# A change to a kernel

A Trainium2 kernel in Tile for eight cores. Each change is traced through the code before it is run; then its result is given, and at the end why.

## The inputs

From the reference program:

~~~python
kernel_name = 'mk_seq_postln_d1_jaxref_r4_2bd950'
~~~

The reference program's inputs, by name, type and shape, before any split over the cores:

~~~text
L0_attn_x: bfloat16 [2, 2048, 256]
L0_attn_time_decay: bfloat16 [256]
L0_attn_time_first: bfloat16 [256]
L0_attn_time_mix_k: bfloat16 [1, 1, 256]
L0_attn_time_mix_v: bfloat16 [1, 1, 256]
L0_attn_time_mix_r: bfloat16 [1, 1, 256]
L0_attn_Wk: bfloat16 [256, 256]
L0_attn_Wv: bfloat16 [256, 256]
L0_attn_Wr: bfloat16 [256, 256]
L0_attn_Wo: bfloat16 [256, 256]
L0_ffn_W1: bfloat16 [8, 256, 1024]
L0_ffn_b1: bfloat16 [8, 1024]
L0_ffn_W2: bfloat16 [8, 1024, 256]
L0_ffn_b2: bfloat16 [8, 256]
L0_ffn_Wg: bfloat16 [256, 8]
L0_ffn_bg: bfloat16 [8]
~~~

## The kernel

This version passes the check below.

~~~python
import numpy as np
import concourse.bass as bass
from concourse import mybir
from concourse.kernels.custom_comms.operand import get_peer_info
from concourse.libnrt import ArmIdentity
BF = mybir.dt.bfloat16
FP = mybir.dt.float32
HF = mybir.dt.float16
I32 = mybir.dt.int32
U32 = mybir.dt.uint32
ALU = mybir.AluOpType
ACT = mybir.ActivationFunctionType
ENG = mybir.EngineType
X = mybir.AxisListType.X
P = 128
T = 512
NT = 4
C = 256
E = 8
F = 1024
NEG = -1.0e30
FLOOR = -1.0e20
WARM = 7
ORDER = [0, 2, 4, 6, 1, 3, 5, 7]
def input_shard_spec():
    return {}
def _rank_table():
    tab = np.zeros((8, 32), np.float32)
    for r in range(8):
        b, q = divmod(r, 4)
        tab[r, 0] = 0.0 if q == 0 else 1.0
        for s in range(8):
            bs, qs = divmod(s, 4)
            if bs == b and qs < q:
                tab[r, 1 + s] = 512.0 * (q - 1 - qs)
                tab[r, 9 + s] = 0.0
            else:
                tab[r, 1 + s] = 0.0
                tab[r, 9 + s] = NEG
    return tab
def _to_rank0(arm):
    by_logical = {ArmIdentity(k, n=128).logical: ArmIdentity(k, n=128).pa for k in range(128)}
    rank = arm.logical % 8
    return rank, get_peer_info(arm.pa, by_logical[arm.logical - rank])
def kernel(tc, ins, outs):
    nc = tc.nc
    out = outs[0][:, :, :].flatten_outer_dims()
    x = ins["L0_attn_x"][:, :, :].flatten_outer_dims()
    tab = nc.inline_tensor(_rank_table(), name="rank_table")
    with (
        tc.sbuf_pool(name="const", bufs=1) as cp,
        tc.sbuf_pool(name="rot", bufs=2) as rp,
        tc.psum_pool(name="ps", bufs=2) as pp,
        tc.manual_schedule(),
    ):
        _body(tc, nc, ins, out, x, tab, cp, rp, pp)
def _body(tc, nc, ins, out, x, tab, cp, rp, pp):
    V, S, G, PE, Q = nc.vector, nc.scalar, nc.gpsimd, nc.tensor, nc.sync
    groups = [list(range(8))]
    def bank(tag, shape, dt=FP, bufs=2):
        return pp.tile(shape, dt, tag=tag, bufs=bufs, name="bank_" + tag)
    def sb(name, shape, dt=FP, tag=None):
        return cp.tile(shape, dt, name=name, tag=tag or name)
    xs = sb("xs", [P, NT, C], BF)
    prow = sb("prow", [6, P], BF)
    prow2 = sb("prow2", [6, P], BF)
    rt = sb("rt", [P, 32])
    wsb = {n: sb("w" + n, [P, 2, C], BF) for n in ("Wk", "Wv", "Wr", "Wo")}
    pid = Q.partition_id()
    S.preload_act_table_set("exp_and_others")
    for n in ("k", "v", "r", "o"):
        S.dma_start(wsb["W" + n][:], ins["L0_attn_W" + n][:, :].rearrange("(o p) c -> p o c", p=P))
    idf = sb("idf", [P, P])
    G.memset(idf[:], 0.0)
    G.affine_select(out=idf[:], in_=idf[:], compare_op=ALU.not_equal, fill=1.0, base=0, pattern=[[-1, P]], channel_multiplier=1)
    for j, n in enumerate(("k", "v", "r")):
        G.dma_start(prow[2 * j : 2 * j + 2, :], ins["L0_attn_time_mix_" + n][:, :, :].flatten().rearrange("(o p) -> o p", p=P))
    G.dma_start(prow2[0:2, :], ins["L0_attn_time_decay"][:].rearrange("(o p) -> o p", p=P))
    G.dma_start(prow2[2:4, :], ins["L0_attn_time_first"][:].rearrange("(o p) -> o p", p=P))
    Q.dma_start(xs[:], x[bass.ds(pid * T, T), :].rearrange("(i p) c -> p i c", p=P))
    Q.dma_start(prow2[4:6, :], x[bass.ds((pid * T + 4095) % 4096, 1), :].rearrange("a (o p) -> (a o) p", p=P))
    Q.dma_start(rt[:], tab[bass.ds(pid, 1), :].partition_broadcast(P))
    wg = sb("wg", [P, 2, E], BF)
    Q.dma_start(wg[:], ins["L0_ffn_Wg"][:, :].rearrange("(o p) e -> p o e", p=P))
    bgr = sb("bgr", [1, E], BF)
    Q.dma_start(bgr[:], ins["L0_ffn_bg"][:].unsqueeze(0))
    brow = sb("brow", [80, P], BF)
    Q.dma_start(brow[0:64, :], ins["L0_ffn_b1"][:, :].rearrange("e (f p) -> (e f) p", p=P))
    Q.dma_start(brow[64:80, :], ins["L0_ffn_b2"][:, :].rearrange("e (f p) -> (e f) p", p=P))
    w1, w2 = {}, {}
    for e in ORDER:
        w1[e] = sb(f"w1_{e}", [P, 2, F], BF)
        w2[e] = sb(f"w2_{e}", [P, 8, C], BF)
    def load_expert(e):
        Q.dma_start(w1[e][:], ins["L0_ffn_W1"][e, :, :].rearrange("(o p) f -> p o f", p=P))
        Q.dma_start(w2[e][:], ins["L0_ffn_W2"][e, :, :].rearrange("(o p) d -> p o d", p=P))
    load_expert(ORDER[0])
    load_expert(ORDER[1])
    wz = sb("wz", [P, T], BF)
    V.memset(wz[:], 0.0)
    idb = sb("idb", [P, P], BF)
    V.tensor_copy(idb[:], idf[:])
    nidb = sb("nidb", [P, P], BF)
    V.tensor_scalar_mul(nidb[:], idf[:], -1.0)
    ones = sb("ones", [P, P], BF)
    V.memset(ones[:], 1.0)
    eps = sb("eps", [P, 1])
    V.memset(eps[:], 1.0e-5)
    iot = sb("iot", [P, 1024], HF)
    G.iota(iot[:], pattern=[[1, 1024]], base=1, channel_multiplier=0, allow_small_or_imprecise_dtypes=True)
    utri = sb("utri", [P, P], BF)
    G.memset(utri[:], 1.0)
    G.affine_select(out=utri[:], in_=utri[:], compare_op=ALU.is_gt, fill=0.0, base=0, pattern=[[1, P]], channel_multiplier=-1)
    tokid = sb("tokid", [P, NT])
    G.iota(tokid[:], pattern=[[128, NT]], base=1, channel_multiplier=1, allow_small_or_imprecise_dtypes=True)
    io0 = sb("io0", [P, P], HF)
    G.iota(io0[:], pattern=[[1, P]], base=-127, channel_multiplier=0, allow_small_or_imprecise_dtypes=True)
    io128 = sb("io128", [P, 9])
    G.iota(io128[:], pattern=[[128, 9]], base=1, channel_multiplier=0, allow_small_or_imprecise_dtypes=True)
    iota8 = sb("iota8", [P, E])
    G.iota(iota8[:], pattern=[[1, E]], base=0, channel_multiplier=0, allow_small_or_imprecise_dtypes=True)
    every = [sb(f"every{i}", [P, 7, C], BF) for i in range(NT)]
    xr = sb("xr", [P, 2, C + E], BF)
    zr = sb("zr", [P, 2, C + E], BF)
    G.memset(xr[:], 0.0)
    for ct in range(2):
        G.tensor_copy(xr[:, ct, ct * P : (ct + 1) * P], idb[:])
    G.tensor_copy(xr[:, :, C : C + E], wg[:])
    sta = sb("sta", [48, P])
    str_ = sb("str_", [6, P])
    cc = tc.collective(replica_groups=groups, shared_outs=[sta[:]], sems=1)
    c1 = cc.__enter__()
    warm = bank("k", [P, T])
    for _ in range(WARM):
        PE.matmul(warm[:], lhsT=wz[:, 0:P], rhs=wz[:], start=True, stop=True)
    wA, wB, wps = {}, {}, {}
    def w_transpose(n, tag):
        wps[n] = [bank(tag, [P, C], BF) for ct in range(2)]
        for ct in range(2):
            for dt in range(2):
                PE.transpose(wps[n][ct][:, dt * P : (dt + 1) * P], wsb[n][:, dt, ct * P : (ct + 1) * P], idb[:])
        if n != "Wo":
            wA[n] = sb("wA" + n, [P, 2, C], BF)
            wB[n] = sb("wB" + n, [P, 2, C], BF)
    par = sb("par", [P, 6])
    om = sb("om", [P, 6])
    def w_mix(n, dve=(1,)):
        j = "kvr".index(n[1])
        for ct in range(2):
            m = 2 * j + ct
            for w, f in ((wA[n], par), (wB[n], om)):
                if ct in dve:
                    V.tensor_scalar_mul(w[:, ct, :], wps[n][ct][:], f[:, m : m + 1])
                else:
                    S.activation(w[:, ct, :], wps[n][ct][:], ACT.Copy, scale=f[:, m : m + 1])
    w_transpose("Wk", "m")
    pt = bank("a", [P, 6], BF)
    PE.transpose(pt[:], prow[:], idb[0:6, 0:6])
    V.tensor_copy(par[:], pt[:])
    V.tensor_scalar(om[:], par[:], -1.0, 1.0, ALU.mult, ALU.add)
    w_mix("Wk")
    xT = sb("xT", [P, 2, T + 2], BF)
    xps = []
    for ct in range(2):
        ps = bank("e", [P, T], BF)
        for i in range(NT):
            PE.transpose(ps[:, i * P : (i + 1) * P], xs[:, i, ct * P : (ct + 1) * P], idb[:])
        xps.append(ps)
    V.tensor_copy(xT[:, 0, 1 : T + 1], xps[0][:])
    S.copy(xT[:, 1, 1 : T + 1], xps[1][:])
    pt2 = bank("a", [P, 6], BF)
    PE.transpose(pt2[:], prow2[:], idb[0:6, 0:6])
    par2 = sb("par2", [P, 6])
    V.tensor_copy(par2[:], pt2[:])
    V.tensor_scalar_mul(xT[:, :, 0], par2[:, 4:6], rt[:, 0:1])
    wdec = sb("wdec", [P, 2])
    S.activation(wdec[:], par2[:, 0:2], ACT.Exp)
    V.tensor_scalar_mul(wdec[:], wdec[:], -1.0)
    wend = sb("wend", [P, 2])
    V.tensor_scalar_mul(wend[:], wdec[:], float(T))
    ramp = [sb(f"ramp{ct}", [P, T], tag=f"ramp{ct}") for ct in range(2)]
    S.activation(ramp[0][:], iot[:, 0:T], ACT.Copy, scale=wdec[:, 0:1])
    w_transpose("Wv", "m")
    w_mix("Wv")
    S.activation(ramp[1][:], iot[:, 0:T], ACT.Copy, scale=wdec[:, 1:2])
    u = par2[:, 2:4]
    ucl = sb("ucl", [P, 2])
    V.tensor_scalar(ucl[:], u, -1.0, 40.0, ALU.mult, ALU.add)
    cw = sb("cw", [P, 2, E])
    oo = sb("oo", [P, 2, E + 1])
    V.memset(oo[:, :, E : E + 1], FLOOR)
    for ct in range(2):
        V.scalar_tensor_tensor(cw[:, ct, :], rt[:, 1:9], wdec[:, ct : ct + 1], rt[:, 9:17], ALU.mult, ALU.add)
    def project(n, dt, tag, stop=True):
        ps = bank(tag, [P, T])
        ds = slice(dt * P, (dt + 1) * P)
        for ct in range(2):
            PE.matmul(ps[:], lhsT=wA[n][:, ct, ds], rhs=xT[:, ct, 1 : T + 1], start=ct == 0, stop=False)
            PE.matmul(ps[:], lhsT=wB[n][:, ct, ds], rhs=xT[:, ct, 0:T], start=False, stop=stop and ct == 1)
        return ps
    kps = [project("Wk", 0, "k"), project("Wk", 1, "k")]
    vps = [project("Wv", 0, "a")]
    w_transpose("Wr", "m")
    vps.append(project("Wv", 1, "a"))
    st = sb("st", [P, 2, 3])
    top = sb("top", [P, 2])
    no = sb("no", [P, 2])
    g = [sb(f"g{ct}", [P, T], tag=f"g{ct}") for ct in range(2)]
    ge = [sb(f"ge{ct}", [P, T], BF, tag=f"ge{ct}") for ct in range(2)]
    gv = sb("gv", [P, T], BF)
    v = [sb(f"v{ct}", [P, T], BF) for ct in range(2)]
    for ct in range(2):
        V.tensor_tensor_reduce(g[ct][:], kps[ct][:], ramp[ct][:], 1.0, NEG, ALU.subtract, ALU.max, top[:, ct : ct + 1])
        V.tensor_scalar_mul(no[:, ct : ct + 1], top[:, ct : ct + 1], -1.0)
    V.tensor_tensor(st[:, :, 0], top[:], wend[:], ALU.add)
    for ct in range(2):
        S.activation(ge[ct][:], g[ct][:], ACT.Exp, bias=no[:, ct : ct + 1], accum_out=st[:, ct, 1:2])
        S.copy(v[ct][:], vps[ct][:])
    w_mix("Wr")
    for ct in range(2):
        V.scalar_tensor_tensor(gv[:], ge[ct][:], 1.0, v[ct][:], ALU.mult, ALU.mult, accum_out=st[:, ct, 2:3])
    kbs = [project("Wk", 0, "a", stop=False)]
    stp = bank("m", [6, P])
    PE.transpose(stp[:], st[:].rearrange("p a b -> p (a b)"), idf[:])
    V.tensor_copy(str_[:], stp[:])
    inc = c1.remote_dma_broadcast_einops(sta[:], str_[:], remote_sem=c1.sems[0], repeat="R q c -> S (R q) c")
    c1.wait_inc(c1.sems[0], inc, acquire=[sta[:]])
    cc.__exit__(None, None, None)
    yst = [sb(f"yst{j}", [P, 2, T], BF) for j in range(2)]
    oL = [sb(f"oL{ct}", [P, T]) for ct in range(2)]
    th = []
    for ct in range(2):
        V.tensor_tensor_scan(oL[ct][:], wdec[:, ct : ct + 1].to_broadcast([P, T]), kps[ct][:], NEG, ALU.add, ALU.max)
    for ct in range(2):
        rps = project("Wr", ct, "m")
        t_ = sb(f"th{ct}", [P, T], BF)
        S.activation(t_[:], rps[:], ACT.Tanh, scale=0.5)
        G.tensor_scalar(t_[:], t_[:], 1.0, 1.0, ALU.add, ALU.mult)
        th.append(t_)
    kes = [project("Wk", 0, "e", stop=False)]
    S.preload_act_table_set("natural_log_exp_and_others")
    mark = sb("mark", [1, 8])
    Q.dma_start(mark[:], sta[0:1, 0:8])
    for e in ORDER[2:]:
        load_expert(e)
    sp = bank("m", [P, 48])
    PE.transpose(sp[:], sta[:], idf[0:48, 0:48])
    spv = sp[:].rearrange("p (r c k) -> p c r k", r=8, c=2)
    wps["Wo"] = bank("m", [P, 2, C], BF)
    for ct in range(2):
        for dt in range(2):
            PE.transpose(wps["Wo"][:, ct, dt * P : (dt + 1) * P], wsb["Wo"][:, dt, ct * P : (ct + 1) * P], idb[:])
    kbs.append(project("Wk", 1, "a", stop=False))
    ob = sb("ob", [P, 2, T + 2], BF)
    V.tensor_tensor(oo[:, :, 0:E], cw[:], spv[:, :, :, 0], ALU.add)
    V.reduce_max(ob[:, :, 0], oo[:], axis=X)
    for ct in range(2):
        V.scalar_tensor_tensor(ob[:, ct, 1 : T + 1], ramp[ct][:], ob[:, ct, 0:1], oL[ct][:], ALU.add, ALU.max)
        if ct == 0:
            V.tensor_tensor(oo[:], oo[:], ob[:, :, 0:1].to_broadcast([P, 2, E + 1]), ALU.subtract)
            S.activation(oo[:], oo[:], ACT.Exp)
            S.activation(zr[:, :, 0:C], wps["Wo"][:], ACT.Copy, scale=0.5)
    pq = sb("pq", [P, 2, 2, E])
    for k in range(2):
        V.tensor_tensor(pq[:, k, :, :], oo[:, :, 0:E], spv[:, :, :, 1 + k], ALU.mult)
    pq0 = sb("pq0", [P, 2, 2])
    V.reduce_sum(pq0[:], pq[:], axis=X)
    a2p = []
    for ct in range(2):
        if ct == 1:
            kes.append(project("Wk", 1, "e", stop=False))
        cur, nxt = ob[:, ct, 0:T], ob[:, ct, 1 : T + 1]
        ap_ = bank("k", [P, T])
        PE.matmul(kbs[ct][:], lhsT=nidb[:], rhs=nxt, start=False, stop=True)
        PE.matmul(ap_[:], lhsT=idb[:], rhs=cur, start=True, stop=False)
        PE.matmul(ap_[:], lhsT=nidb[:], rhs=nxt, start=False, stop=True)
        PE.matmul(kes[ct][:], lhsT=nidb[:], rhs=cur, start=False, stop=True)
        a2p.append(ap_)
    a2 = [sb(f"a2{ct}", [P, T], tag=f"g{ct}") for ct in range(2)]
    b2 = [sb(f"b2{ct}", [P, T], BF) for ct in range(2)]
    ee = [sb(f"ee{ct}", [P, T], BF, tag=f"ge{ct}") for ct in range(2)]
    bv = [sb(f"bv{ct}", [P, T], BF) for ct in range(2)]
    ev = [sb(f"ev{ct}", [P, T], BF) for ct in range(2)]
    qp = [sb(f"qp{ct}", [P, 2, T + 2], BF) for ct in range(2)]
    den = [sb(f"den{ct}", [P, T], BF) for ct in range(2)]
    lden = [sb(f"lden{ct}", [P, T], tag=f"ramp{ct}") for ct in range(2)]
    rec = [sb(f"rec{ct}", [P, T], BF) for ct in range(2)]
    thr = [sb(f"thr{ct}", [P, T], BF) for ct in range(2)]
    num = [sb(f"num{ct}", [P, T], BF) for ct in range(2)]
    z = [sb(f"z{ct}", [P, T], BF) for ct in range(2)]
    def scan(ct, k, add):
        V.tensor_tensor_scan(qp[ct][:, k, 1 : T + 1], a2[ct][:], add[:], pq0[:, k, ct : ct + 1], ALU.mult, ALU.add)
    for ct in range(2):
        G.tensor_copy(qp[ct][:, :, 0], pq0[:, :, ct])
        S.activation(b2[ct][:], kbs[ct][:], ACT.Exp)
        S.activation(a2[ct][:], a2p[ct][:], ACT.Exp, bias=wdec[:, ct : ct + 1])
        V.tensor_scalar(kes[ct][:, 0:1], kes[ct][:, 0:1], ucl[:, ct : ct + 1], None, ALU.min)
        S.activation(ee[ct][:], kes[ct][:], ACT.Exp, bias=u[:, ct : ct + 1])
        if ct == 0:
            wot = sb("wot", [P, 2, C], BF)
            S.activation(wot[:], wsb["Wo"][:], ACT.Copy, scale=0.5)
            V.tensor_tensor(bv[0][:], b2[0][:], v[0][:], ALU.mult)
            scan(0, 0, b2[0])
            V.tensor_scalar_min(ee[0][:], ee[0][:], 1.0e18)
            G.tensor_tensor(ev[0][:], ee[0][:], v[0][:], ALU.mult)
            V.tensor_tensor(den[0][:], qp[0][:, 0, 0:T], ee[0][:], ALU.add)
            scan(0, 1, bv[0])
    G.tensor_tensor(bv[1][:], b2[1][:], v[1][:], ALU.mult)
    wogp = bank("m", [P, 2, E])
    for ct in range(2):
        for dt in range(2):
            PE.matmul(wogp[:, ct, :], lhsT=wot[:, dt, ct * P : (ct + 1) * P], rhs=wg[:, dt, :], start=dt == 0, stop=dt == 1)
    S.copy(zr[:, :, C : C + E], wogp[:])
    gp = bank("m", [P, 2, E])
    for dt in range(2):
        PE.matmul(gp[:, 0, :], lhsT=ones[:], rhs=wg[:, dt, :], start=dt == 0, stop=dt == 1)
    PE.matmul(gp[:, 1, :], lhsT=ones[0:1, :], rhs=bgr[:], start=True, stop=True)
    gsb = sb("gsb", [P, 2, E])
    S.activation(gsb[:, 0, :], gp[:, 0, :], ACT.Copy, scale=-1.0)
    S.copy(gsb[:, 1, :], gp[:, 1, :])
    bt = bank("m", [P, 80], BF)
    PE.transpose(bt[:], brow[:], idb[0:80, 0:80])
    bias = sb("bias", [P, 80])
    S.copy(bias[:], bt[:])
    def warm(k, rhs=None):
        ps = bank("e", [P, T])
        for _ in range(k):
            PE.matmul(ps[:], lhsT=wz[:, 0:P], rhs=wz[:] if rhs is None else rhs, start=True, stop=True)
    aps = []
    for i in range(NT):
        ps = bank("mk"[i % 2], [P, C + E])
        for ct in range(2):
            PE.matmul(ps[:], lhsT=xT[:, ct, 1 + i * P : 1 + (i + 1) * P], rhs=xr[:, ct, :], start=ct == 0, stop=False)
        aps.append(ps)
    warm(7)
    S.activation(lden[0][:], den[0][:], ACT.Ln)
    S.activation(rec[0][:], lden[0][:], ACT.Exp, scale=-1.0)
    scan(1, 0, b2[1])
    V.tensor_scalar_min(ee[1][:], ee[1][:], 1.0e18)
    V.tensor_tensor(den[1][:], qp[1][:, 0, 0:T], ee[1][:], ALU.add)
    S.activation(lden[1][:], den[1][:], ACT.Ln)
    S.activation(rec[1][:], lden[1][:], ACT.Exp, scale=-1.0)
    G.tensor_tensor(num[0][:], qp[0][:, 1, 0:T], ev[0][:], ALU.add)
    G.tensor_tensor(ev[1][:], ee[1][:], v[1][:], ALU.mult)
    G.tensor_tensor(thr[0][:], th[0][:], rec[0][:], ALU.mult)
    scan(1, 1, bv[1])
    V.tensor_tensor(num[1][:], qp[1][:, 1, 0:T], ev[1][:], ALU.add)
    V.tensor_tensor(thr[1][:], th[1][:], rec[1][:], ALU.mult)
    V.tensor_tensor(z[1][:], num[1][:], thr[1][:], ALU.mult)
    V.tensor_tensor(z[0][:], num[0][:], thr[0][:], ALU.mult)
    for t_ in (*yst, *every):
        G.memset(t_[:], 0.0)
    x1 = sb("x1", [P, NT, C], BF)
    mv = sb("mv", [P, NT, 2])
    rstd = sb("rstd", [P, NT])
    nmr = sb("nmr", [P, NT])
    for dt in (1, 0):
        for i in range(NT):
            PE.matmul(aps[i][:], lhsT=z[dt][:, i * P : (i + 1) * P], rhs=zr[:, dt, :], start=False, stop=dt == 0)
    warm(14)
    def bc_t(a, n=NT):
        return a.unsqueeze(2).to_broadcast([P, n, E])
    def bc_e(a, n=NT):
        return a.unsqueeze(1).to_broadcast([P, n, E])
    lg = sb("lg", [P, NT, E])
    tmp = sb("tmp", [P, NT, E])
    mx = sb("mx", [P, NT, E])
    ix = sb("ix", [P, NT, E], U32)
    bst = sb("bst", [P, NT, 6])
    for i in range(NT):
        V.bn_stats(bst[:, i, :], aps[i][:, 0:C])
    for i in range(NT):
        V.bn_aggr(mv[:, i, :], bst[:, i, :])
    S.activation(rstd[:], mv[:, :, 1], ACT.Ln, bias=eps[:])
    S.activation(rstd[:], rstd[:], ACT.Exp, scale=-0.5)
    for i in range(NT):
        V.scalar_tensor_tensor(lg[:, i, :], gsb[:, 0, :], mv[:, i, 0:1], aps[i][:, C : C + E], ALU.mult, ALU.add)
    V.scalar_tensor_tensor(nmr[:], mv[:, :, 0], -1.0, rstd[:], ALU.mult, ALU.mult)
    V.tensor_tensor(lg[:], lg[:], bc_t(rstd[:]), ALU.mult)
    V.tensor_tensor(lg[:], lg[:], bc_e(gsb[:, 1, :]), ALU.add)
    for i in range(NT):
        S.activation(x1[:, i, :], aps[i][:, 0:C], ACT.Identity, scale=rstd[:, i : i + 1], bias=nmr[:, i : i + 1])
    S.preload_act_table_set("gelu_and_others")
    for i in range(NT):
        V.max(mx[:, i, :], lg[:, i, :])
    for i in range(NT):
        V.max_index(ix[:, i, :], mx[:, i, :], lg[:, i, :])
    oh = sb("oh", [P, 2, NT, E])
    for k in range(2):
        V.tensor_tensor(oh[:, k, :, :], bc_e(iota8[:]), bc_t(ix[:, :, k]), ALU.is_equal)
    mask = sb("mask", [P, NT, E], BF)
    V.tensor_tensor(mask[:], oh[:, 0, :, :], oh[:, 1, :, :], ALU.add)
    cntp = bank("a", [P, E])
    for i in range(NT):
        PE.matmul(cntp[:], lhsT=ones[:], rhs=mask[:, i, :], start=i == 0, stop=i == NT - 1)
    posp = bank("a", [P, NT, E])
    for i in range(NT):
        for j in range(i):
            PE.matmul(posp[:, i, :], lhsT=ones[:], rhs=mask[:, j, :], start=j == 0, stop=False)
        PE.matmul(posp[:, i, :], lhsT=utri[:], rhs=mask[:, i, :], start=i == 0, stop=True)
    warm(3)
    cnti = sb("cnti", [1, E], I32)
    V.tensor_scalar_max(cnti[:], cntp[0:1, :], 1.0)
    lpos = sb("lpos", [P, NT, E])
    V.scalar_tensor_tensor(lpos[:], posp[:], 1.0, mask[:], ALU.add, ALU.mult)
    ds_ = {}
    def one_hot(n):
        ds_[n] = d = rp.tile([P, NT, T], BF, name="d")
        for i in range(NT):
            V.tensor_scalar(d[:, i, :].shape_from_register(shp["dve", ORDER[n]]), iot[:, 0:T].shape_from_register(shp["dve", ORDER[n]]), lpos[:, i, ORDER[n] : ORDER[n] + 1], None, ALU.is_equal)
    skip = "a count of at most 512 tokens, clamped to 1 from below"
    _, cv = nc.values_load_multi_w_load_instructions(cnti[0:1, :], engines=[ENG.PE, ENG.Activation, ENG.DVE], min_val=1, max_val=512, skip_runtime_bounds_check_because=skip)
    shp = {}
    def shapes(n):
        e = ORDER[n]
        for eng, nm in ((PE, "pe"), (S, "act"), (V, "dve")):
            r_ = eng.shape_register(e)
            eng.move_shape([r_], [[(1, cv[e])]])
            shp[nm, e] = r_
    xgs = {}
    def gather(n, h):
        e = ORDER[n]
        if h == 0:
            xgs[n] = rp.tile([P, 2, T], BF, name="xg")
        ps = bank("m", [P, T])
        for i in range(NT):
            PE.matmul(ps[:].shape_from_register(shp["pe", e]), lhsT=x1[:, i, h * P : (h + 1) * P], rhs=ds_[n][:, i, :].shape_from_register(shp["pe", e]), start=i == 0, stop=i == NT - 1)
        if n == 0 and h == 1:
            S.activation(xgs[n][:, h, :].shape_from_register(shp["act", e]), ps[:].shape_from_register(shp["act", e]), ACT.Copy)
        else:
            V.tensor_copy(xgs[n][:, h, :].shape_from_register(shp["dve", e]), ps[:].shape_from_register(shp["dve", e]))
    shapes(0)
    one_hot(0)
    gather(0, 0)
    gather(0, 1)
    warm(2)
    shapes(1)
    one_hot(1)
    cnts = sb("cnts", [P, E])
    incl = sb("incl", [P, E])
    sto = sb("sto", [P, E])
    sti = sb("sti", [1, E], I32)
    gpos = sb("gpos", [P, NT, E])
    gk = sb("gk", [P, 2, NT])
    gm = sb("gm", [P, 2, NT])
    wk = sb("wk", [P, 2, NT])
    ge8 = sb("ge8", [P, 8, 9])
    bh = sb("bh", [P, 2, NT, 8])
    tg = sb("tg", [P, 2, NT, E])
    tw = sb("tw", [P, 2, NT, 8, 2], HF)
    by_order = dict(two=2)
    V.tensor_copy(cnts[:].rearrange("p (two a) -> p two a", **by_order), cntp[:].rearrange("p (a two) -> p two a", **by_order))
    V.tensor_tensor_scan(incl[:], ones[:, 0:E], cnts[:], 0.0, ALU.mult, ALU.add)
    V.tensor_tensor(sto[:].rearrange("p (a two) -> p two a", **by_order), incl[:].rearrange("p (two a) -> p two a", **by_order), cnts[:].rearrange("p (two a) -> p two a", **by_order), ALU.subtract)
    V.tensor_copy(sti[:], sto[0:1, :])
    skip = "a prefix sum of the 1024 choices"
    _, sv = nc.values_load_multi_w_load_instructions(sti[0:1, :], engines=[ENG.Pool], min_val=0, max_val=1024, skip_runtime_bounds_check_because=skip)
    _, svl = nc.values_load_multi_w_load_instructions(sti[0:1, 7:8], engines=[ENG.DVE], min_val=0, max_val=1024, skip_runtime_bounds_check_because=skip)
    dg = sb("dg", [P, 2, NT, P], HF)
    tws = sb("tws", [P, 8, 2])
    dT = sb("dT", [P, 8, T], BF)
    def slots_a():
        V.tensor_tensor(gpos[:], lpos[:], bc_e(sto[:]), ALU.add)
        for k in range(2):
            V.tensor_tensor(tmp[:], gpos[:], oh[:, k, :, :], ALU.mult)
            V.reduce_sum(gk[:, k, :], tmp[:], axis=X)
    def slots_a():
        G.tensor_tensor(wk[:, 1, :], mx[:, :, 1], mx[:, :, 0], ALU.subtract)
        G.tensor_tensor(gpos[:], lpos[:], bc_e(sto[:]), ALU.add)
        for k in range(2):
            G.tensor_tensor(tg[:, k, :, :], gpos[:], oh[:, k, :, :], ALU.mult)
    def slots_b():
        V.reduce_sum(gk[:], tg[:], axis=X)
        V.tensor_tensor(ge8[:], gk[:].rearrange("p k i -> p (k i)").unsqueeze(2).to_broadcast([P, 8, 9]), io128[:].unsqueeze(1).to_broadcast([P, 8, 9]), ALU.is_ge)
        V.reduce_sum(gm[:].rearrange("p k i -> p (k i)"), ge8[:], axis=X)
        V.scalar_tensor_tensor(gm[:], gm[:], -128.0, gk[:], ALU.mult, ALU.add)
        S.activation(wk[:, 1, :], wk[:, 1, :], ACT.Tanh, scale=0.5)
        G.tensor_scalar(wk[:, 0, :], wk[:, 1, :], -0.5, 0.5, ALU.mult, ALU.add)
        G.tensor_scalar(wk[:, 1, :], wk[:, 1, :], 0.5, 0.5, ALU.mult, ALU.add)
        G.tensor_tensor(bh[:].rearrange("p k i b -> p (k i) b"), ge8[:, :, 0:8], ge8[:, :, 1:9], ALU.subtract)
        for k in range(2):
            G.tensor_tensor(tw[:, k, :, :, 0], bh[:, k, :, :], tokid[:].unsqueeze(2).to_broadcast([P, NT, 8]), ALU.mult)
            G.tensor_tensor(tw[:, k, :, :, 1], bh[:, k, :, :], wk[:, k, :].unsqueeze(2).to_broadcast([P, NT, 8]), ALU.mult)
    def slots_e(k, i):
        V.tensor_scalar(dg[:, k, i, :], io0[:], gm[:, k, i : i + 1], None, ALU.is_equal)
    def slots_c():
        twp = bank("m", [P, 8, 2])
        for k in range(2):
            for i in range(NT):
                PE.matmul(twp[:], lhsT=dg[:, k, i, :], rhs=tw[:, k, i, :, :], start=k == 0 and i == 0, stop=k == 1 and i == NT - 1)
        V.tensor_copy(tws[:], twp[:])
    def slots_d(b):
        V.tensor_scalar(dT[:, b, :], iot[:, 0:T], tws[:, b, 0:1], tws[:, b, 1:2], ALU.is_equal, ALU.mult)
    extra = {n: [] for n in range(E)}
    extra[0] = [slots_a]
    extra[1] = [slots_b, lambda: [slots_e(0, i) for i in range(NT)], lambda: [slots_e(1, i) for i in range(NT)]]
    extra[2] = [lambda: None, slots_c]
    for b in range(8):
        extra[3 + b // 2].append(lambda b=b: slots_d(b))
    ys = sb("ys", [P, 2, 1024 + T], BF)
    cc = tc.collective(replica_groups=groups, shared_outs=[t[:] for t in every], sems=NT)
    c2 = cc.__enter__()
    yp, a = {}, {}
    def mm1(n, f):
        e = ORDER[n]
        if f == 0:
            yp[n] = [bank("ae"[n % 2], [P, T]) for h in range(2)]
        hp = bank("kkm"[(8 * n + f + 1) % 3], [P, T])
        for h in range(2):
            PE.matmul(hp[:].shape_from_register(shp["pe", e]), lhsT=w1[e][:, h, f * P : (f + 1) * P], rhs=xgs[n][:, h, :].shape_from_register(shp["pe", e]), start=h == 0, stop=h == 1)
        a[n, f] = t_ = rp.tile([P, T], BF, tag="a", bufs=6, name="a")
        S.activation(t_[:].shape_from_register(shp["act", e]), hp[:].shape_from_register(shp["act", e]), ACT.Gelu if e % 2 == 0 else ACT.Silu, bias=bias[:, e * 8 + f : e * 8 + f + 1])
    def mm2(n, f):
        e = ORDER[n]
        for h in range(2):
            PE.matmul(yp[n][h][:].shape_from_register(shp["pe", e]), lhsT=w2[e][:, f, h * P : (h + 1) * P], rhs=a[n, f][:].shape_from_register(shp["pe", e]), start=f == 0, stop=f == 7)
    def y_out(n):
        e = ORDER[n]
        yt_ = yst[n % 2]
        for h in range(2):
            V.tensor_scalar(yt_[:, h, :].shape_from_register(shp["dve", e]), yp[n][h][:].shape_from_register(shp["dve", e]), bias[:, 64 + 2 * e + h : 65 + 2 * e + h], None, ALU.add)
        if n < E - 1:
            G.tensor_copy(ys[:, :, bass.ds(sv[e], T)], yt_[:])
        else:
            V.tensor_copy(ys[:, :, bass.ds(svl[0], T)], yt_[:])
    LAG = 2
    for s in range(8 * E + LAG):
        n, f = divmod(s, 8)
        if s == 8 * 4 + 2:
            gather(5, 0)
            gather(5, 1)
        if n < E:
            mm1(n, f)
        if n < E - 1 and f in (2, 4) and n != 4:
            gather(n + 1, f // 4)
        if s >= LAG:
            mm2(*divmod(s - LAG, 8))
        if f == 5 and 0 < n:
            y_out(n - 1)
        if n < E - 2 and f == 5:
            shapes(n + 2)
            one_hot(n + 2)
        if n < E and f in (5, 6, 7) and extra[n]:
            extra[n].pop(0)()
    y_out(E - 1)
    def warm_end(k):
        ps = bank("k", [P, T])
        for _ in range(k):
            PE.matmul(ps[:], lhsT=wz[:, 0:P], rhs=wz[:], start=True, stop=True)
    warm_end(5)
    yt = sb("yt", [P, 8, C], BF)
    for b in range(8):
        ps = bank("ke"[b % 2], [P, C], BF)
        for h in range(2):
            PE.transpose(ps[:, h * P : (h + 1) * P], ys[:, h, b * P : (b + 1) * P], idb[:])
        (V.tensor_copy if b % 2 == 0 else S.copy)(yt[:, b, :], ps[:])
    S.preload_act_table_set("natural_log_exp_and_others")
    mine = [sb(f"mine{i}", [P, C], BF) for i in range(NT)]
    mv2 = sb("mv2", [P, NT, 2])
    rs2 = sb("rs2", [P, NT])
    pso = []
    for i in range(NT):
        ps = bank("ma"[i % 2], [P, C])
        PE.matmul(ps[:], lhsT=idb[:], rhs=x1[:, i, :], start=True, stop=False)
        for b in range(8):
            PE.matmul(ps[:], lhsT=dT[:, b, i * P : (i + 1) * P], rhs=yt[:, b, :], start=False, stop=b == 7)
        pso.append(ps)
    def finish(i):
        V.tensor_scalar(mine[i][:], pso[i][:], mv2[:, i, 0:1], rs2[:, i : i + 1], ALU.subtract, ALU.mult)
        Q.dma_start(out[i * P : (i + 1) * P, :], mine[i][:])
        for arm in tc.SwitchCoreId([ENG.Pool], n=128):
            rank, to = _to_rank0(arm)
            if rank:
                c2.remote_dma(every[i][:, rank - 1, :], mine[i][:], remote_sem=c2.sems[i], pid=to.peer_pid, routing_id=to.peer_routing_id, dma_engine_mask=to.peer_dma_mask)
            else:
                if i == 0:
                    c2.wait_entry_barrier(synchronizes=[])
                c2.wait_inc(c2.sems[i], 3 * 16 + 4 * 8, acquire=[every[i][:]])
    for i in range(NT):
        bs = rp.tile([P, 6], FP, name="bs")
        V.bn_stats(bs[:], pso[i][:])
        V.bn_aggr(mv2[:, i, :], bs[:])
        S.activation(rs2[:, i : i + 1], mv2[:, i, 1:2], ACT.Ln, bias=eps[:])
        S.activation(rs2[:, i : i + 1], rs2[:, i : i + 1], ACT.Exp, scale=-0.5)
        if i:
            finish(i - 1)
    finish(NT - 1)
    for i in range(NT):
        Q.dma_start(out[T:, :].rearrange("(r t) c -> t r c", t=T)[i * P : (i + 1) * P, :, :], every[i][:])
    cc.__exit__(None, None, None)
~~~

## The check

Each version is built for the chip and then run in the instruction-level simulator with its race detector on. The run must end, and the outputs must be finite and agree with the reference within bounds. A version can fail by a data race, a semaphore race, a deadlock, NaN or inf, wrong values, a read of memory that it has not written, or a refusal by the build. The simulator fills memory that was never written with NaN and refuses most reads of bytes that still belong to an earlier tile. Tile gives a tile its slot at its first write; tiles of one tag take their slots in the order in which the code first writes them, while other ready work may be reordered; a deadlock over slots is found when the kernel is built. The race detector takes semaphore waits and drains, with what follows from them, as order. Queue order serves between TensorE's matmuls and transposes, except in the row-tile case below; on another engine it does not order a compute instruction's write after an earlier compute instruction's read, whatever the distance. It also counts as data races, when nothing orders them, two engines on one PSUM bank and 32-partition quadrant, reads included; two matmuls from different row tiles of one tiling mode into one bank and quadrant; and two Pool instructions in which different Q7 cores both read or both write the same 16 partitions, the cores being counted from each operand's start partition. A wait on an engine's compute instruction covers its earlier compute instructions. Most reads of SBUF or PSUM bytes last written under another tensor's name are refused, padding included.

## Change 1, to the kernel above

~~~diff
--- before.py
+++ after.py
@@ -450,12 +450,17 @@
     tw = sb("tw", [P, 2, NT, 8, 2], HF)
     by_order = dict(two=2)
     V.tensor_copy(cnts[:].rearrange("p (two a) -> p two a", **by_order), cntp[:].rearrange("p (a two) -> p two a", **by_order))
-    V.tensor_tensor_scan(incl[:], ones[:, 0:E], cnts[:], 0.0, ALU.mult, ALU.add)
-    V.tensor_tensor(sto[:].rearrange("p (a two) -> p two a", **by_order), incl[:].rearrange("p (two a) -> p two a", **by_order), cnts[:].rearrange("p (two a) -> p two a", **by_order), ALU.subtract)
-    V.tensor_copy(sti[:], sto[0:1, :])
-    skip = "a prefix sum of the 1024 choices"
-    _, sv = nc.values_load_multi_w_load_instructions(sti[0:1, :], engines=[ENG.Pool], min_val=0, max_val=1024, skip_runtime_bounds_check_because=skip)
-    _, svl = nc.values_load_multi_w_load_instructions(sti[0:1, 7:8], engines=[ENG.DVE], min_val=0, max_val=1024, skip_runtime_bounds_check_because=skip)
+    sv = {}
+    def starts():
+        V.tensor_tensor_scan(incl[:], ones[:, 0:E], cnts[:], 0.0, ALU.mult, ALU.add)
+        V.tensor_tensor(sto[:].rearrange("p (a two) -> p two a", **by_order), incl[:].rearrange("p (two a) -> p two a", **by_order), cnts[:].rearrange("p (two a) -> p two a", **by_order), ALU.subtract)
+        V.tensor_copy(sti[:], sto[0:1, :])
+        skip = "a prefix sum of the 1024 choices"
+        _, regs = nc.values_load_multi_w_load_instructions(sti[0:1, :], engines=[ENG.Pool], min_val=0, max_val=1024, skip_runtime_bounds_check_because=skip)
+        sv.update(enumerate(regs))
+    def last_start():
+        _, regs = nc.values_load_multi_w_load_instructions(sti[0:1, 7:8], engines=[ENG.DVE], min_val=0, max_val=1024, skip_runtime_bounds_check_because="a prefix sum of the 1024 choices")
+        sv["last"] = regs[0]
     dg = sb("dg", [P, 2, NT, P], HF)
     tws = sb("tws", [P, 8, 2])
     dT = sb("dT", [P, 8, T], BF)
@@ -492,11 +497,13 @@
     def slots_d(b):
         V.tensor_scalar(dT[:, b, :], iot[:, 0:T], tws[:, b, 0:1], tws[:, b, 1:2], ALU.is_equal, ALU.mult)
     extra = {n: [] for n in range(E)}
-    extra[0] = [slots_a]
-    extra[1] = [slots_b, lambda: [slots_e(0, i) for i in range(NT)], lambda: [slots_e(1, i) for i in range(NT)]]
-    extra[2] = [lambda: None, slots_c]
+    extra[0] = [starts, slots_a]
+    extra[1] = [lambda: None, lambda: None, slots_b]
+    extra[2] = [lambda: [slots_e(0, i) for i in range(NT)], lambda: [slots_e(1, i) for i in range(NT)]]
+    extra[3] = [slots_c]
     for b in range(8):
-        extra[3 + b // 2].append(lambda b=b: slots_d(b))
+        extra[4 + b // 3].append(lambda b=b: slots_d(b))
+    extra[6].append(last_start)
     ys = sb("ys", [P, 2, 1024 + T], BF)
     cc = tc.collective(replica_groups=groups, shared_outs=[t[:] for t in every], sems=NT)
     c2 = cc.__enter__()
@@ -522,7 +529,7 @@
         if n < E - 1:
             G.tensor_copy(ys[:, :, bass.ds(sv[e], T)], yt_[:])
         else:
-            V.tensor_copy(ys[:, :, bass.ds(svl[0], T)], yt_[:])
+            V.tensor_copy(ys[:, :, bass.ds(sv["last"], T)], yt_[:])
     LAG = 2
     for s in range(8 * E + LAG):
         n, f = divmod(s, 8)
~~~

### Trace

1. Hunks in the diff's order.
 - Hunk 1: the scan into `incl`, the subtraction into `sto`, the cast into `sti` and the Pool load of eight registers move into `starts()`. The DVE load of `sti[0:1, 7:8]` moves into `last_start()`. `sv` becomes a dict with keys 0..7 and "last". The `cnts` copy out of `cntp` stays in place.
 - Hunk 2: the `extra` table is redistributed. `starts`, `slots_a`, `slots_b`, `slots_e`, `slots_c`, `slots_d` and `last_start` get new steps, and `twp` (tag "m") moves within its rotation.
 - Hunk 3: the last `y_out` indexes with `sv["last"]` instead of `svl[0]`.

2. Does every entry of `extra` get popped? The line is `if n < E and f in (5, 6, 7) and extra[n]: extra[n].pop(0)()`, so each n has three chances.
 - extra[0] has 2: `starts` at s=5, `slots_a` at s=6.
 - extra[1] has 3: nothing at 13 and 14, `slots_b` at 15.
 - extra[2] has 2: `slots_e(0,·)` at 21, `slots_e(1,·)` at 22.
 - extra[3] has 1: `slots_c` at 29.
 - For b=0..7, `4 + b // 3` gives 4,4,4,5,5,5,6,6. So d0..d2 run at 37..39, d3..d5 at 45..47, and d6, d7 at 53, 54.
 - `extra[6].append(last_start)` makes three entries there; the third is popped at s=55.
 Nothing is left over, and all eight column blocks of `dT` are written before the final matmuls read `dT[:, b, ...]`.

3. Does the build meet a missing key? `y_out(n - 1)` runs when `f == 5 and 0 < n`, first at s=13 with n-1=0, e=ORDER[0]=0. `sv.update(enumerate(regs))` ran at s=5. A middle trip is s=37: y_out(3), e=6, key 6 present. At s=61, y_out(6) has e=5. The last one, `y_out(E - 1)`, follows the loop and takes `sv["last"]`, set at s=55. The loop's tail s=64, 65 has f=0, 1 and calls no `y_out`. `svl` has no remaining use. `regs` is the second element of the result that `cv[e]` and the old `sv[e]` indexed, so iterating and `regs[0]` fit it.

4. Is the right start loaded for the last expert? ORDER[7]=7, and `sti[0:1, 7:8]` is expert 7's entry of `sto`, which is rearranged back to expert order by `"p (a two) -> p two a"`. The maximum is 1024, and 1024+512=1536 is exactly the width of `ys`. The access stays in bounds.

5. `starts()` reads `ones[:, 0:E]` and `cnts`. `cnts` is written by the retained `V.tensor_copy(cnts...)` before the loop. Does the move lengthen the life of PSUM tile `cntp`, tag "a" with two slots? The yp[0] tiles need those slots when `mm2(0,0)` first writes at s=2. The last reader of `cntp` is still the `cnts` copy before the loop, and `posp`'s reader `lpos` is earlier still. Both slots are therefore released by instructions already issued; a `cntp` read inside `starts` would have come too late, and there is none.

6. `slots_a` on Pool at s=6 (the second definition is the effective one) reads `sto`, `lpos`, `mx`, `oh`. `sto` is written by V at s=5, earlier in program order, so Tile's dependency tracking puts a wait there. Its outputs `tg` and `wk[:,1]` are consumed by `slots_b` at s=15. All Pool operands start at partition 0, so no two Q7 cores share a 16-partition block.

7. Register loads: Pool loads `sti` after V's cast, a tracked write then read across engines. The DVE load at s=55 reads bytes V itself wrote at s=5. The Trainium skill's vector page warns that the pipeline drain does not make a same-engine read after write safe. Here the tracked dependency on `sti` supplies the wait, and fifty steps of DVE work that itself waits on other engines lie between. `sti` is never rewritten, so no write follows either read. Live ranges of the loaded registers become shorter, so register pressure does not rise on DVE or Pool.

8. Could the moved V work make a cycle? At s=5 V has `one_hot(2)` and then the scan. `one_hot(2)` reuses the "d" slot of ds_[0], whose readers `gather(0,0)` and `gather(0,1)` were issued before the loop. The scan needs only `ones` and `cnts`. Pool's load waits on V, and V at that point waits on no later Pool instruction. `y_out(0)`'s Pool copy comes at s=13.

9. `slots_b` at s=15: `gk` from `tg`, then `ge8`, `gm`, the Tanh on ACT, then Pool writes `bh` and `tw`. ACT's Tanh sits after `mm1(1,7)`'s activation; its input comes from Pool at s=6. Pool then waits for ACT and V instructions already issued. `slots_e` at 21 and 22 reads `gm` and fills all eight `dg` blocks; `io0` is constant. Every reader follows its writer, and `gm`'s in-place scaling ends before either `slots_e`.

10. Slots of tag "m" around `slots_c` at s=29. `mm1` takes "m" when (8n+f+1)%3==2. At s=28, 29%3=2, so hp(3,4) is on "m"; then `gather(4,1)` at the same step takes the other slot. At s=29, 30%3=0 gives "k", and then `twp` follows on hp(3,4)'s slot. hp(3,4)'s reader is ACT's activation at s=28, already issued. The next "m" tile is hp(3,7) at s=31 (32%3=2), which takes the gather's slot; that gather's reader is V's copy at s=28. At s=34 the special `gather(5,0)` and `gather(5,1)` come before `mm1`. The first takes `twp`'s slot, and `V.tensor_copy(tws[:], twp[:])` was issued at s=29. The rotation never needs a reader that comes later in the code.

11. Is a bank shared by two engines or two groups? `twp` is a tile of its own, with one group of eight matmuls: `start` only for k=0, i=0 and `stop` on k=1, i=3. This is one `first_mm` clear in its bank, as the PSUM rule asks. Its operands `dg` (V) and `tw` (Pool) were completed under waits.

12. `slots_d` from s=37 reads `tws` written at s=29. `ys` writes stay ordered: Pool writes experts 0..6 of ORDER in sequence, then V writes expert 7's range, overwriting the surplus columns of earlier 512-wide blocks. Both are writes into one tile with overlapping possible ranges, so Tile orders them, and the transposes read afterwards. The arithmetic is unaltered, hence the values too.

13. Weighing: the change only relocates work to later steps, and each consumer stays behind its producer. The riskiest new access is Pool's dynamic write into `ys` through `sv[e]` at s=13, closed by `extra[0] = [starts, slots_a]`, which loads the registers at s=5. The next riskiest, `sv["last"]`, is closed by the third entry of extra[6] at s=55. A residual doubt is how the builder handles register loads inside the open collective, which the printed lines do not show. The forecast is a pass.

Verdict before the run: it passes the check (chance of passing: 90 in 100).

### Result

The version passed the check.

## Why change 1 passed

A near version deadlocked:

~~~text
concourse.bass_interp.DeadlockException: Deadlock detected!
Tile bank_a_689 (needed by I-713, InstMatmult from kernel.py::523) is waiting for a slot of tag 'a' of pool 'ps' (bufs=2); all of that tag's slots are held by bank_a_583, bank_a_688.
If the tiles on a line above must be live at the same time, raise bufs= for their tag or give some of them another tag.
Core 0, ins I-715, InstMatmult from kernel.py::517 deadlocked waiting for instruction I-713, InstMatmult from kernel.py::523 to start in instruction I-715
Core 0, ins I-716, InstMatmult from kernel.py::517 deadlocked waiting for instruction I-715, InstMatmult from kernel.py::517 to start in instruction I-716
[cut]
~~~

From that version to this one:

~~~diff
--- before.py
+++ after.py
@@ -450,7 +450,7 @@
     tw = sb("tw", [P, 2, NT, 8, 2], HF)
     by_order = dict(two=2)
+    V.tensor_copy(cnts[:].rearrange("p (two a) -> p two a", **by_order), cntp[:].rearrange("p (a two) -> p two a", **by_order))
     sv = {}
     def starts():
-        V.tensor_copy(cnts[:].rearrange("p (two a) -> p two a", **by_order), cntp[:].rearrange("p (a two) -> p two a", **by_order))
         V.tensor_tensor_scan(incl[:], ones[:, 0:E], cnts[:], 0.0, ALU.mult, ALU.add)
         V.tensor_tensor(sto[:].rearrange("p (a two) -> p two a", **by_order), incl[:].rearrange("p (two a) -> p two a", **by_order), cnts[:].rearrange("p (two a) -> p two a", **by_order), ALU.subtract)
~~~

The easiest place to break was the lifetime of `cntp`, a tile of tag "a" with `bufs=2`. `yp[0]` takes two tiles of that tag, first written by `mm2(0, 0)` at s=2, while `starts` runs only at s=5. The change leaves `V.tensor_copy(cnts[:]...cntp[:]...)` before the loop, so the last read of `cntp` precedes that demand; `starts` then reads only SBUF.

The near version had that copy inside `starts`. Its message shows `bank_a_689` waiting for a slot while `bank_a_583` and `bank_a_688` hold both. Counted from the hunk headers, line 523 is the matmul of `mm2`, so 688 and 689 are the two tiles of `yp[0]`. 583 is `cntp`: `posp` was freed once `lpos` was formed, and the one line that differs is the last read of `cntp`. The second-half matmul of `mm2(0, 0)` waits for the copy at s=5. On the Vector queue that copy stands behind the `gather(1, 1)` evacuation of s=4, whose matmuls follow `mm2(0, 0)` on TensorE: a cycle. I-715 and I-716 come from line 517, by the same count the matmul of `mm1`, and wait behind I-713.

The rule: a slot is freed only after its tile's last use (here the last read of `cntp`), and by the stated check a cycle over slots is refused at build.

The trace in hindsight. The forecast was right. Step 5 decided it: it names `cntp`, tag "a", the two slots needed at s=2, and says a `cntp` read inside `starts` "would have come too late", which is exactly the near version's failure. The recount agrees: pops at 5, 6, 13 to 15, 21, 22, 29, 37 to 39, 45 to 47 and 53 to 55; 1024+512=1536; the "m" rotation at s=28, 29, 31 and 34. Step 13 ranks the `ys` write above the slot lifetime, although the near run shows the latter as the edge. Its residual doubt about register loads inside the open collective was a guess, left to unseen builder behaviour; the result settles it for the build and the simulator. The version was not run on a chip.

To carry over. When work is deferred into a pipelined loop, check whether the moved lines include the last reader of a PSUM tile whose tag the loop reuses earlier, counting the slots at the loop's first writes.
